# A change to a kernel

A Trainium2 kernel in raw Bass. Each change is traced through the code before it is run; then its result is given, and at the end why.

## The inputs

The reference program's inputs, by name, type and shape:

~~~text
x: float32 [32, 128, 128]
ctx_1024: float32 [32, 128, 128]
mask_BxS2_if1: int32 [32, 128]
L0_attn_W_in: float32 [128, 512]
L0_attn_conv_w: float32 [256, 1, 4]
L0_attn_conv_b: float32 [256]
L0_attn_W_x: float32 [256, 96]
L0_attn_W_dt: float32 [64, 256]
L0_attn_b_dt: float32 [256]
L0_attn_W_out: float32 [256, 128]
L0_attn_A_log: float32 [256, 16]
L0_attn_D: float32 [256]
L0_xattn_Wq: float32 [128, 128]
L0_xattn_Wk: float32 [128, 128]
L0_xattn_Wv: float32 [128, 128]
L0_xattn_Wo: float32 [128, 128]
L0_xattn_bo: float32 [128]
L0_ffn_gate_w: float32 [8, 128]
L0_ffn_w1: float32 [8, 512, 128]
L0_ffn_w2: float32 [8, 128, 512]
L0_ffn_w3: float32 [8, 512, 128]
~~~

## The kernel

This version passes the check below. Parts that the changes do not touch are left out, as marked.

~~~python
import concourse.bass as bass
from concourse import mybir
from contextlib import ExitStack
F32 = mybir.dt.float32
BF16 = mybir.dt.bfloat16
I32 = mybir.dt.int32
U32 = mybir.dt.uint32
ALU = mybir.AluOpType
ACT = mybir.ActivationFunctionType
AX = mybir.AxisListType
P = 128
B, L, D = 32, 128, 128
S = 4
G = B // S
T = S * L
DIN, NST, DTR, KCONV = 256, 16, 64, 4
H, HD = 16, 8
AHEAD = 3
E, F = 8, 512
FC = F // P
STRIDE = B * L + P
NT = (2 * B * L + E * (P - 1)) // P + 1
NT += -NT % 4
EPS = 1e-5
NEG = -1e30
RESET = 1e25
ROUTER_LINKS = 21
def build(nc, a, out):
    ctx = ExitStack()
    with ctx:
        def sb(name, shape, dt=F32):
            return ctx.enter_context(nc.sbuf_tensor(name, shape, dt))
        def sem(name):
            return ctx.enter_context(nc.semaphore(name))
# ... lines 35 to 82 left out
        du = sb("du", [P, 2, T])
# ... lines 84 to 89 left out
        sx = sb("sx", [P, S, D])
        stats = sb("stats", [P, S, 6])
        mv = sb("mv", [P, S, 2])
        lnv = sb("lnv", [P, S])
        rstd = sb("rstd", [P, S])
# ... lines 95 to 135 left out
        posf = sb("posf", [P, S, 2])
        pos = sb("pos", [P, S, 2], I32)
        posf_all = sb("posf_all", [P, B, 2])
        idxf_all = sb("idxf_all", [P, B, 2])
        shift = sb("shift", [P, E])
        part = sb("part", [P, B, 2])
        pos_all = sb("pos_all", [P, B, 2], I32)
        tail_f = sb("tail_f", [P, E])
        tail_i = sb("tail_i", [P, E], I32)
        pcol = sb("pcol", [P, 1])
        erow = sb("erow", [P, E])
        cnt = sb("cnt", [P, E])
        k128 = sb("k128", [P, B])
        full = u[:, 0:2, :].rearrange("p h t -> p (h t)")[:, 0:(E) * B].rearrange("p (a b) -> p a b", b=B)
        ntile = sb("ntile", [P, E])
        ones8 = sb("ones8", [P, E])
        cum = sb("cum", [P, E])
        lastt = sb("lastt", [1, 1])
        jrow = sb("jrow", [1, NT + 4])
        jc = sb("jc", [1, NT + 4])
        ind = sres[0:1, 0:2, :].rearrange("p h t -> p (h t)")[:, 0:(NT + 4) * E].rearrange("p (a b) -> p a b", b=E)
        jump = sb("jump", [1, E])
        wsum = yg[0:1, 0:2, :].rearrange("p h t -> p (h t)")[:, 0:(NT + 4) * E].rearrange("p (a b) -> p a b", b=E)
        t_e = sb("t_e", [1, NT + 4])
        t_row = sb("t_row", [1, NT + 4])
        t_tmp = sb("t_tmp", [1, NT + 4])
        table = sb("table", [1, 2, NT + 4], I32)
        xs = qk[:, 0, :].rearrange("p (b d) -> p b d", b=4)
        xsT = qk[:, 1, 0:2 * P].rearrange("p (b n) -> p b n", b=2)
        sl = zabs
        gg = zpos
        gT = delta[:, :, :].rearrange("p b (c n) -> p b c n", c=FC)
        ys = aoT[:, 0:2 * D].rearrange("p (b d) -> p b d", b=2)
        idx = sb("idx", [P, 2 * S], I32)
        yk = du[:, :, :].rearrange("p k (s d) -> p (k s) d", s=S)
        acc = sx
        fin = x1
        bank = [ctx.enter_context(nc.psum_tensor(f"bank{i}", [P, 512], F32)) for i in (0, 1)]
        quad = ctx.enter_context(nc.psum_tensor("quad", [P, 4, 512], F32))
        bank += [quad[:, i] for i in range(4)]
        pair = ctx.enter_context(nc.psum_tensor("pair", [P, 2, 512], F32))
        bank += [pair[:, i] for i in range(2)]
        bank = [b if i > 1 else b[:, :] for i, b in enumerate(bank)]
        y_ps = quad[:, 2:4]
        xg = nc.dram_tensor("xg", (E * STRIDE, D), F32, kind="Internal").ap()
        yl = nc.dram_tensor("yl", (NT * P, D), F32, kind="Internal").ap()
        names = """passed w_load w13_load pool_const dve_const act_const
        x_load ctx_load mask_load w2_load xT_ps xT_sb conv_ps res_ps u_sb sres_sb bc_ps dtl_ps bc_hi bc_res1 bc_mid_s bc3_sb dtl_sb
        z_ps zabs_sb zexp_sb softp delta_sb du_sb delta_set
        b_ps b_sb bu_sb a_ps h_sb c_ps hc_sb y_sum yg_sb o_ps
        ln_sum ln_stat ln_var ln_log ln_rstd x1_sb x1b_sb x1T_ps x1T_sb cT_ps cT_sb proj_ps v_ps v_sb rot_sb qk_sb k_heads_sb
        pad_sb mask_sb s_ps s_max s_neg p_sb rden_sb pn_sb pT_ps pT_sb pv_ps ao_own_sb aoT_sb wo_ps
        x2_sb x2T_ps x2T_sb lg_ps route gexp_sb rank_ps pos_sb scat x2_sent
        tail tail_scat table_sb table_link
        xs_load0 xs_load1 xs_load2 xs_load3 xsT_ps xsT_sb up_ps silu_sb gate_sb gT_ps gT_sb y_ps_s y_sb y_store0 y_store1
        idx_sb gath acc_s f_sum f_stat f_var f_log f_rstd fin_sb fin_store""".split()
        s = {n: sem(n) for n in names}
        xr = a["x"].rearrange("(g s) t d -> g t s d", s=S)
        cr = a["ctx_1024"].rearrange("(g s) t d -> g t s d", s=S)
        mr = a["mask"].rearrange("(g t) -> g t", t=T)
        outr = out.rearrange("(g s) t d -> g t s d", s=S)
        block = ctx.enter_context(nc.Block())
        W_LOADS = []
        def load(dst, src):
            W_LOADS.append((dst, src))
        load(w_in[:, :], a["W_in"])
        load(conv_taps, a["conv_w"].partition_broadcast(P))
        load(conv_b[:, :], a["conv_b"])
        load(w_dtl[:, :, :], a["W_x"][:, :, 0:DTR])
        for r in range(3):
            load(w_bc[:, :, r, :], a["W_x"][:, :, DTR:DTR + 2 * NST])
        load(w_dt[:, :], a["W_dt"])
        load(b_dt[:, :], a["b_dt"])
        load(w_out[:, :, :], a["W_out"])
        load(a_log[:, :, :], a["A_log"])
        load(d_col[:, :], a["D"])
        for dst, n in ((wqT, "WqT"), (wqrT, "WqrT"), (wkT, "WkT"), (wkrT, "WkrT"), (wvT, "WvT"), (woT, "WoT")):
            load(dst[:, :], a[n])
        load(bo_b[:, :], a["bo"].partition_broadcast(P))
        load(rope[:, :, :], a["rope"])
        load(gate_wT[:, :], a["gate_wT"])
        NW = len(W_LOADS)
        def early(eng, which):
            for n in which.split():
                eng.sem_inc(s[n], 16 if n in ("y_store0", "y_store1", "fin_store") else 1)
        def plain(eng):
            eng.sem_inc(s["passed"], 1)
        @block.sync
        def _(sp):
            early(sp, "y_store0 y_store1 fin_store")
            sp.dma_start(xn[:, :, :], xr[0]).then_inc(s["x_load"], 16)
            for dst, src in W_LOADS:
                sp.dma_start(dst, src).then_inc(s["w_load"], 16)
            def group_in(g, dst, src, count):
                sp.dma_start(dst[:, :, :], src[bass.ds(g, 1)].rearrange("g t s d -> (g t) s d")).then_inc(s[count], 16)
            def mask_in(g):
                sp.dma_start(mask_b[:, :], mr[bass.ds(g, 1)].rearrange("a t -> (a t)").partition_broadcast(P)).then_inc(s["mask_load"], 16)
            group_in(0, cn, cr, "ctx_load")
            mask_in(0)
            for dst, src in ((w1, a["w1T"]), (w3, a["w3T"])):
                sp.dma_start(dst[:, :, :], src).then_inc(s["w13_load"], 16)
            with sp.Fori(0, G - 1) as g:
                sp.wait_ge(s["cT_ps"], g + 1)
                plain(sp)
                group_in(g + 1, cn, cr, "ctx_load")
                sp.wait_ge(s["ln_sum"], 1 + g * 2 + 1)
                plain(sp)
                group_in(g + 1, xn, xr, "x_load")
                sp.wait_ge(s["pad_sb"], 1 + g + 1)
                plain(sp)
                mask_in(g + 1)
            sp.wait_ge(s["pv_ps"], G * 4 * S)
            sp.dma_start(w2, a["w2T"]).then_inc(s["w2_load"], 16)
            sp.wait_ge(s["table_sb"], 1)
            sp.wait_ge(s["scat"], G * 2 * S * 16)
            sp.wait_ge(s["tail_scat"], E * 16)
            def rows_in(j, b):
                r = sp.value_load(table[0:1, 1, bass.ds(j, 1)], min_val=0, max_val=E * STRIDE - P)
                sp.dma_start(xs[:, b, :], xg[bass.ds(r, P), :]).then_inc(s[f"xs_load{b}"], 16)
            for j in range(3):
                rows_in(j, j)
            with sp.Fori(0, NT // 4) as it:
                for b in range(4):
                    j = it * 4 + b
                    sp.wait_ge(s["xsT_ps"], 1 + j)
                    plain(sp)
                    rows_in(j + 3, (b + 3) % 4)
                    sp.wait_ge(s["y_sb"], 1 + j + 1)
                    plain(sp)
                    sp.dma_start(yl[bass.ds(j * P, P), :], ys[:, b % 2, :]).then_inc(s[f"y_store{b % 2}"], 16)
            with sp.Fori(0, G) as g:
                sp.wait_ge(s["fin_sb"], g * S + S)
                plain(sp)
                sp.dma_start(outr[bass.ds(g, 1)].rearrange("g t s d -> (g t) s d"), fin[:, :, :]).then_inc(s["fin_store"], 16)
            sp.wait_ge(s["fin_store"], 16 + 16 * G)
        @block.gpsimd
        def _(pool):
# ... lines 273 to 275 left out
            def link(ins):
                cs[0] += 1
                ins.then_inc(s["pool_const"], 1)
                pool.wait_ge(s["pool_const"], cs[0])
# ... lines 280 to 293 left out
            link(g_.memset(ones8[:, :], 1.0))
            link(g_.iota(iota8[:, :], pattern=[[1, E]], base=0, channel_multiplier=0, allow_small_or_imprecise_dtypes=True))
            link(g_.iota(base[:, :], pattern=[[STRIDE, E]], base=0, channel_multiplier=0, allow_small_or_imprecise_dtypes=True))
            link(g_.iota(erow[:, :], pattern=[[STRIDE, E]], base=0, channel_multiplier=0, allow_small_or_imprecise_dtypes=True))
            link(g_.iota(pcol[:, :], pattern=[[1, 1]], base=0, channel_multiplier=1, allow_small_or_imprecise_dtypes=True))
            link(g_.iota(k128[:, :], pattern=[[P, B]], base=0, channel_multiplier=0, allow_small_or_imprecise_dtypes=True))
            link(g_.iota(jrow[:, :], pattern=[[1, NT + 4]], base=0, channel_multiplier=0, allow_small_or_imprecise_dtypes=True))
            def work(g):
                pool.wait_ge(s["softp"], g + 1)
                pool.wait_ge(s["a_ps"], 1 + g * 2 * NST)
                g_.tensor_tensor(delta[:, :, :], zpos[:, :, :], zabs[:, :, :], ALU.add).then_inc(s["delta_sb"], 1)
                pool.wait_ge(s["delta_sb"], 1 + g + 1)
                g_.tensor_tensor(du[:, :, :], delta[:, :, :], u[:, :, :], ALU.mult).then_inc(s["du_sb"], 1)
                pool.wait_ge(s["du_sb"], g + 1)
                plain(pool)
                for h in range(2):
                    last = g_.memset(delta[:, h, :].rearrange("p (s t) -> p s t", s=S)[:, :, 0:1], RESET)
                    last.then_inc(s["delta_set"], 1)
                for n in range(NST):
                    pool.wait_ge(s["b_sb"], 1 + g * NST + n + 1)
                    pool.wait_ge(s["h_sb"], 1 + g * 2 * NST + max(0, 2 * n - 2))
                    g_.tensor_tensor(bu[:, n % 2], du[:, :, :], b_row[:, n % (AHEAD + 1), :].unsqueeze(1).broadcast_to((P, 2, T)),
                                     ALU.mult).then_inc(s["bu_sb"], 1)
                pool.wait_ge(s["mask_load"], g * 16 + 16)
                plain(pool)
                g_.tensor_scalar(pad[:, :], mask_b[:, :], 0.0, NEG, ALU.is_equal, ALU.mult).then_inc(s["pad_sb"], 1)
                pool.wait_ge(s["pad_sb"], 1 + g + 1)
# ... lines 321 to 325 left out
                    g_.tensor_tensor(qk[:, i, :], rot[:, 2 * i, :], rot[:, 2 * i + 1, :], ALU.add).then_inc(s["qk_sb"], 1)
                pool.wait_ge(s["x1_sb"], g * S + S)
                pool.wait_ge(s["ln_sum"], 1 + g * 2)
                g_.tensor_tensor(x1b[:, :, :], x1[:, :, :], bo_b[:, :].unsqueeze(1).broadcast_to((P, S, D)), ALU.add).then_inc(s["x1b_sb"], 1)
            def scatter(g):
                pool.wait_ge(s["pos_sb"], 1 + g + 1)
                plain(pool)
                for t in range(S):
                    for k in range(2):
                        pool.indirect_dma_start(xg[:, :], bass.IndirectOffsetOnAxis(ap=pos[:, t, k:k + 1], axis=0),
                                                x2[:, t, :], None).then_inc(s["scat"], 16)
                pool.wait_ge(s["scat"], (g + 1) * 2 * S * 16)
                pool.sem_inc(s["x2_sent"], 1)
            work(0)
            with pool.Fori(1, G) as g:
                work(g)
                scatter(g - 1)
            scatter(G - 1)
            pool.wait_ge(s["tail"], 2)
            for e in range(E):
                pool.indirect_dma_start(xg[:, :], bass.IndirectOffsetOnAxis(ap=tail_i[:, e:e + 1], axis=0),
                                        zrow[:, :], None).then_inc(s["tail_scat"], 16)
            for b in range(2):
                pool.wait_ge(s[f"y_store{b}"], 16 + NT // 2 * 16)
            with pool.Fori(0, G) as g:
                pool.wait_ge(s["idx_sb"], g + 1)
                pool.wait_ge(s["acc_s"], 1 + g * 2 * S)
                plain(pool)
                for i in range(2 * S):
                    pool.indirect_dma_start(yk[:, i, :], None, yl[:, :], bass.IndirectOffsetOnAxis(ap=idx[:, i:i + 1], axis=0)).then_inc(s["gath"], 16)
        @block.scalar
        def _(act):
            A = nc.scalar.activation
            early(act, "a_ps b_sb")
            act.wait_ge(s["w_load"], 16 * NW)
            act.wait_ge(s["pool_const"], 17)
            A(a_neg[:, :, :], a_log[:, :, :], ACT.Exp).then_inc(s["act_const"], 1)
            act.wait_ge(s["dve_const"], 9)
            def x_in(m):
                act.wait_ge(s["xT_ps"], m + 1)
                A(xT[:, :, KCONV - 1:], bank[7].rearrange("p (s t) -> p s t", s=S), ACT.Copy).then_inc(s["xT_sb"], 1)
            def silus(m):
                nc.scalar.preload_act_table_set("silu_and_others")
                for h in range(2):
                    act.wait_ge(s["conv_ps"], m * 2 + h + 1)
                    A(u[:, h, :], bank[h], ACT.Silu, bias=conv_b[:, h:h + 1]).then_inc(s["u_sb"], 1)
                for h in range(2):
                    act.wait_ge(s["res_ps"], m * 2 + h + 1)
                    A(sres[:, h, :], bank[6 + h], ACT.Silu).then_inc(s["sres_sb"], 1)
                nc.scalar.preload_act_table_set("natural_log_exp_and_others")
            def bc_hi(m):
                act.wait_ge(s["bc_ps"], m + 1)
                A(bc3[:, :], bank[0][0:96, :], ACT.Copy).then_inc(s["bc_hi"], 1)
                act.wait_ge(s["dtl_ps"], m + 1)
                A(dtl[:, :], bank[1][0:DTR, :], ACT.Copy).then_inc(s["dtl_sb"], 1)
            def bc_middle(m):
                act.wait_ge(s["bc_res1"], m + 1)
                A(bc_mid[:, :], bc_rest[:, :], ACT.Copy).then_inc(s["bc_mid_s"], 1)
            def step_parts(m):
                act.wait_ge(s["delta_sb"], 1 + m)
                for h in range(2):
                    act.wait_ge(s["z_ps"], m * 2 + h + 1)
                    A(zabs[:, h, :], bank[6 + h], ACT.Abs, bias=b_dt[:, h:h + 1]).then_inc(s["zabs_sb"], 1)
                    A(zpos[:, h, :], bank[6 + h], ACT.Relu, bias=b_dt[:, h:h + 1]).then_inc(s["zabs_sb"], 1)
            def step_exp(m):
                act.wait_ge(s["zabs_sb"], m * 4 + 4)
                A(zabs[:, :, :], zabs[:, :, :], ACT.Exp, scale=-1.0).then_inc(s["zexp_sb"], 1)
            def step_log(m):
                act.wait_ge(s["zexp_sb"], m + 1)
                A(zabs[:, :, :], zabs[:, :, :], ACT.Ln, bias=one_col[:, :]).then_inc(s["softp"], 1)
            def group(g, last):
                def b_out(n):
                    act.wait_ge(s["b_ps"], g * NST + n + 1)
                    act.wait_ge(s["bu_sb"], 1 + g * NST + max(0, n - AHEAD))
                    A(b_row[:, n % (AHEAD + 1), :], bank[n % 2], ACT.Copy).then_inc(s["b_sb"], 1)
# ... lines 401 to 411 left out
                def ln_scale(k):
                    act.wait_ge(s["ln_var"], g * 2 + k + 1)
                    A(lnv[:, :], mv[:, :, 1], ACT.Ln, bias=eps_col[:, :]).then_inc(s["ln_log"], 1)
                    act.wait_ge(s["ln_log"], g * 2 + k + 1)
                    A(rstd[:, :], lnv[:, :], ACT.Exp, scale=-0.5).then_inc(s["ln_rstd"], 1)
                def exps(t, k):
                    act.wait_ge(s["s_neg"], g * 8 + 2 * t + k + 1)
                    if t >= 2:
                        act.wait_ge(s["pT_ps"], g * 16 + 4 * (t - 2) + 2 * k + 2)
                    for h in range(8 * k, 8 * k + 8):
                        c, j = divmod(h, 4)
                        last = A(prob[:, t % 2, c, j, :], bank[2 + c][:, j * L:(j + 1) * L], ACT.Exp, bias=nmax[:, t % 2, h:h + 1],
                                 accum_out=den[:, t % 2, h:h + 1])
                    last.then_inc(s["p_sb"], 1)
                def pT_out(t, c):
                    act.wait_ge(s["pT_ps"], g * 16 + 4 * t + c + 1)
                    A(pT[:, c % 2], bank[6 + c % 2].rearrange("p (j q) -> p j q", j=4), ACT.Copy).then_inc(s["pT_sb"], 1)
# ... lines 429 to 455 left out
                act.wait_ge(s["x2T_ps"], g + 1)
                A(x2T[:, :], bank[0], ACT.Copy).then_inc(s["x2T_sb"], 1)
                act.wait_ge(s["route"], 1 + g * ROUTER_LINKS + 12)
                A(gexp[:, :, :, :], gap[:, :, :, :], ACT.Exp, scale=-1.0).then_inc(s["gexp_sb"], 1)
            x_in(0)
            silus(0)
            bc_hi(0)
            bc_middle(0)
            step_parts(0)
            step_exp(0)
            step_log(0)
            with act.Fori(0, G - 1) as g:
                group(g, False)
            group(G - 1, True)
            def x_out(j, b):
                act.wait_ge(s["xsT_ps"], 1 + j + 1)
                A(xsT[:, b, :], bank[7][:, b * P:(b + 1) * P], ACT.Copy).then_inc(s["xsT_sb"], 1)
            def silu(j, b):
                act.wait_ge(s["up_ps"], 1 + 2 * j + 1)
                A(sl[:, b, :], bank[b], ACT.Silu).then_inc(s["silu_sb"], 1)
            nc.scalar.preload_act_table_set("silu_and_others")
            x_out(0, 0)
            x_out(1, 1)
            silu(0, 0)
            with act.Fori(0, NT // 2) as it:
                for b in range(2):
                    j = it * 2 + b
                    act.wait_ge(s["gT_ps"], j + 1)
                    A(gT[:, b], bank[4 + b].rearrange("p (c n) -> p c n", c=FC), ACT.Copy).then_inc(s["gT_sb"], 1)
                    x_out(j + 2, b)
                    silu(j + 1, 1 - b)
            with act.Fori(0, G) as g:
                act.wait_ge(s["f_var"], g + 1)
                A(lnv[:, :], mv[:, :, 1], ACT.Ln, bias=eps_col[:, :]).then_inc(s["f_log"], 1)
                act.wait_ge(s["f_log"], g + 1)
                A(rstd[:, :], lnv[:, :], ACT.Exp, scale=-0.5).then_inc(s["f_rstd"], 1)
        @block.vector
        def _(dve):
            v_ = nc.vector
            TT = v_.tensor_tensor
            early(dve, "ln_sum h_sb hc_sb acc_s route pos_sb gate_sb y_sb")
            dve.wait_ge(s["w_load"], 16 * NW)
            dve.wait_ge(s["pool_const"], 17)
            v_.tensor_copy(identb[:, :], ident[:, :]).then_inc(s["dve_const"], 1)
            v_.tensor_reduce(out=hot[:, :], in_=ident[:, :].rearrange("p (h d) -> p h d", h=H), axis=AX.X, op=ALU.add).then_inc(s["dve_const"], 1)
            TT(w_conv[:, :, :], conv_taps, w_in[:, 0:DIN].unsqueeze(1).broadcast_to((P, KCONV, DIN)), ALU.mult).then_inc(s["dve_const"], 1)
            for h in range(2):
                last = v_.tensor_scalar(d_diag[:, h, :], ident[:, :], d_col[:, h:h + 1], None, ALU.mult)
            last.then_inc(s["dve_const"], 1)
            v_.tensor_reduce(out=sel32[:, :], in_=ident[0:96, 0:96].rearrange("p (r j) -> p j r", r=3), axis=AX.X, op=ALU.add).then_inc(s["dve_const"], 1)
            dve.wait_ge(s["dve_const"], 5)
            v_.tensor_reduce(out=own[:, :], in_=hot[:, :].rearrange("p (c j) -> p j c", c=4), axis=AX.X, op=ALU.add).then_inc(s["dve_const"], 1)
            v_.tensor_copy(sel[:, :, :], sel32[:, :].unsqueeze(2).broadcast_to((96, 2 * NST, P))).then_inc(s["dve_const"], 1)
            dve.wait_ge(s["act_const"], 1)
            v_.tensor_scalar(a_neg[:, :, :], a_neg[:, :, :], -1.0, None, ALU.mult).then_inc(s["dve_const"], 1)
            v_.tensor_scalar(jump[:, :], erow[0:1, :], 1.0, None, ALU.mult).then_inc(s["dve_const"], 1)
            dve.wait_ge(s["dve_const"], 9)
            def layer_norm(src, res, dst, g, k, names, per):
# ... lines 514 to 516 left out
                for t in range(S):
                    last = v_.bn_stats(stats[:, t, :], sx[:, t, :])
                last.then_inc(s[n_stat], 1)
                dve.wait_ge(s[n_stat], g * per + k + 1)
                plain(dve)
                for t in range(S):
                    last = v_.bn_aggr(mv[:, t, :], stats[:, t, :])
                last.then_inc(s[n_var], 1)
                dve.wait_ge(s[n_rstd], g * per + k + 1)
                for t in range(S):
                    v_.tensor_scalar(dst[:, t, :], sx[:, t, :], mv[:, t, 0:1], rstd[:, t:t + 1], ALU.subtract, ALU.mult).then_inc(s[n_out], 1)
            def bc_residue(m):
                dve.wait_ge(s["bc_hi"], m + 1)
                TT(bc_rest[:, :], bank[0][0:96, :], bc3[:, :], ALU.subtract).then_inc(s["bc_res1"], 1)
            def bc_low(m):
                dve.wait_ge(s["bc_mid_s"], m + 1)
                TT(bc3[64:96, :], bc_rest[64:96, :], bc_mid[64:96, :], ALU.subtract).then_inc(s["bc3_sb"], 1)
                v_.tensor_copy(bc3[32:64, :], bc_mid[32:64, :]).then_inc(s["bc3_sb"], 1)
            def group(g, last):
                def times_c(n):
                    dve.wait_ge(s["h_sb"], 1 + g * 2 * NST + 2 * n + 2)
                    dve.wait_ge(s["c_ps"], g * NST + n + 1)
                    dve.wait_ge(s["y_sum"], 1 + g * NST + max(0, n - 1))
                    TT(hc[:, n % 2], hst[:, n % 2], bank[2 + n % 2].unsqueeze(1).broadcast_to((P, 2, T)), ALU.mult).then_inc(s["hc_sb"], 1)
# ... lines 541 to 561 left out
                for j in range(4):
                    v_.tensor_scalar(k_heads[:, j, :], qk[:, 1, :], own[:, j:j + 1], None, ALU.mult).then_inc(s["k_heads_sb"], 1)
                def maxima(t, k):
                    sc = quad[:, 2 * k:2 * k + 2].rearrange("p c (j m) -> p (c j) m", j=4)
                    hs = slice(8 * k, 8 * k + 8)
                    dve.wait_ge(s["s_ps"], 1 + g * 8 + 2 * t + k + 1)
                    v_.tensor_reduce(out=smax[:, t % 2, hs], in_=sc, axis=AX.X, op=ALU.max).then_inc(s["s_max"], 1)
                    dve.wait_ge(s["s_max"], g * 8 + 2 * t + k + 1)
                    v_.tensor_scalar(nmax[:, t % 2, hs], smax[:, t % 2, hs], -1.0, None, ALU.mult).then_inc(s["s_neg"], 1)
                def normed(t, k):
                    hs = slice(8 * k, 8 * k + 8)
                    dve.wait_ge(s["p_sb"], g * 8 + 2 * t + k + 1)
                    v_.reciprocal(rden[:, t % 2, hs], den[:, t % 2, hs]).then_inc(s["rden_sb"], 1)
                    dve.wait_ge(s["rden_sb"], g * 8 + 2 * t + k + 1)
                    pr = prob[:, t % 2, 2 * k:2 * k + 2].rearrange("p c j m -> p (c j) m")
                    TT(pr, pr, rden[:, t % 2, hs].unsqueeze(2).broadcast_to((P, 8, L)), ALU.mult).then_inc(s["pn_sb"], 1)
                def own_heads(t):
                    dve.wait_ge(s["pv_ps"], g * 4 * S + 4 * t + 4)
                    TT(ao_own[:, t % 2], bank[t % 2].rearrange("p (j q) -> p j q", j=4), own[:, :].unsqueeze(2).broadcast_to((P, 4, L)),
                       ALU.mult).then_inc(s["ao_own_sb"], 1)
                    dve.wait_ge(s["ao_own_sb"], g * S + t + 1)
                    v_.tensor_reduce(out=aoT[:, t * L:(t + 1) * L], in_=ao_own[:, t % 2].rearrange("p j q -> p q j"), axis=AX.X,
                                     op=ALU.add).then_inc(s["aoT_sb"], 1)
# ... lines 585 to 608 left out
                def link(ins):
                    c[0] += 1
                    ins.then_inc(s["route"], 1)
                    dve.wait_ge(s["route"], 1 + g * ROUTER_LINKS + c[0])
                def both(x):
                    return x.unsqueeze(2).broadcast_to((P, S, 2, E))
# ... lines 615 to 617 left out
                link(v_.tensor_copy(lg[:, :, :], bank[1][:, 0:S * E].rearrange("p (s e) -> p s e", s=S)))
                plain(dve)
                for t in range(S):
                    end = v_.max(m8[:, t, :], lg[:, t, :])
                link(end)
                plain(dve)
                for t in range(S):
                    end = v_.max_index(i8[:, t, :], m8[:, t, :], lg[:, t, :])
                link(end)
                link(v_.tensor_copy(idxf[:, :, :], i8[:, :, 0:2]))
                link(TT(oh[:, :, :, :], iota8[:, :].unsqueeze(1).unsqueeze(1).broadcast_to((P, S, 2, E)),
# ... lines 629 to 633 left out
                link(TT(gap[:, :, :, :], mm, both(lg[:, :, :]), ALU.subtract))
                link(v_.tensor_scalar(thr[:, :, :, :], fac[:, :, :, :], 0.02, None, ALU.mult))
                link(TT(keep[:, :, :, :], thr[:, :, :, :], gap[:, :, :, :], ALU.is_ge))
                c[0] = 12
                link(TT(keep[:, :, 1, :], keep[:, :, 1, :], oh[:, :, 0, :], ALU.is_gt))
                dve.wait_ge(s["gexp_sb"], g + 1)
                link(v_.tensor_scalar(gexp[:, :, :, :], gexp[:, :, :, :], 1.0, None, ALU.min))
                link(TT(gexp[:, :, :, :], gexp[:, :, :, :], keep[:, :, :, :], ALU.mult))
                link(v_.tensor_reduce(out=gsum[:, :, :], in_=gexp[:, :, :, :], axis=AX.X, op=ALU.add))
                link(v_.reciprocal(gates_all[:, bass.ds(g * S, S), :], gsum[:, :, :]))
                dve.wait_ge(s["rank_ps"], g + 1)
                rk = bank[7][:, 0:(S + 1) * E].rearrange("p (s e) -> p s e", e=E)
                link(TT(rank[:, :, :], rk[:, 0:S, :], base[:, :].unsqueeze(1).broadcast_to((P, S, E)), ALU.add))
                link(TT(base[:, :], base[:, :], rk[:, S, :], ALU.add))
                link(TT(prk[:, :, :, :], both(rank[:, :, :]), oh[:, :, :, :], ALU.mult))
                link(v_.tensor_reduce(out=posf[:, :, :], in_=prk[:, :, :, :], axis=AX.X, op=ALU.add))
                assert c[0] == ROUTER_LINKS
                v_.tensor_copy(posf_all[:, bass.ds(g * S, S), :], posf[:, :, :])
                v_.tensor_copy(idxf_all[:, bass.ds(g * S, S), :], idxf[:, :, :])
                v_.tensor_copy(pos[:, :, :], posf[:, :, :]).then_inc(s["pos_sb"], 1)
            bc_residue(0)
            bc_low(0)
            with dve.Fori(0, G - 1) as g:
                group(g, False)
            group(G - 1, True)
            v_.tensor_scalar(tail_f[:, :], base[:, :], pcol[:, 0:1], None, ALU.add).then_inc(s["tail"], 1)
            dve.wait_ge(s["tail"], 1)
            v_.tensor_copy(tail_i[:, :], tail_f[:, :]).then_inc(s["tail"], 1)
            k = [0]
            def tlink(ins):
                k[0] += 1
                ins.then_inc(s["table_link"], 1)
                dve.wait_ge(s["table_link"], k[0])
            N2 = NT + 4
            tlink(TT(cnt[:, :], base[:, :], erow[:, :], ALU.subtract))
            tlink(TT(full[:, :, :], cnt[:, :].unsqueeze(2).broadcast_to((P, E, B)), k128[:, :].unsqueeze(1).broadcast_to((P, E, B)), ALU.is_gt))
            tlink(v_.tensor_reduce(out=ntile[:, :], in_=full[:, :, :], axis=AX.X, op=ALU.add))
            tlink(v_.tensor_tensor_scan(cum[:, :], ones8[:, :], ntile[:, :], 0.0, ALU.mult, ALU.add))
            tlink(v_.tensor_scalar(lastt[:, :], cum[0:1, E - 1:E], -1.0, None, ALU.add))
            tlink(v_.tensor_scalar(jc[:, :], jrow[:, :], lastt[:, 0:1], None, ALU.min))
            tlink(TT(ind[:, :, :], jc[:, :].unsqueeze(2).broadcast_to((1, N2, E)), cum[0:1, :].unsqueeze(1).broadcast_to((1, N2, E)), ALU.is_ge))
            tlink(v_.tensor_reduce(out=t_e[:, :], in_=ind[:, :, :], axis=AX.X, op=ALU.add))
            tlink(v_.tensor_scalar(jump[:, :], ntile[0:1, :], float(-P), float(STRIDE), ALU.mult, ALU.add))
            tlink(TT(wsum[:, :, :], ind[:, :, :], jump[:, :].unsqueeze(1).broadcast_to((1, N2, E)), ALU.mult))
            tlink(v_.tensor_reduce(out=t_row[:, :], in_=wsum[:, :, :], axis=AX.X, op=ALU.add))
            tlink(v_.tensor_scalar(t_tmp[:, :], jc[:, :], float(P), None, ALU.mult))
            tlink(TT(t_row[:, :], t_row[:, :], t_tmp[:, :], ALU.add))
            tlink(v_.tensor_copy(table[:, 0, :], t_e[:, :]))
            v_.tensor_copy(table[:, 1, :], t_row[:, :]).then_inc(s["table_sb"], 1)
            tlink(TT(shift[:, :], cum[:, :], ntile[:, :], ALU.subtract))
            tlink(v_.tensor_scalar(shift[:, :], shift[:, :], float(P), None, ALU.mult))
            tlink(TT(shift[:, :], shift[:, :], erow[:, :], ALU.subtract))
            for e in range(E):
                tlink(v_.tensor_scalar(part[:, :, :], idxf_all[:, :, :], float(e), shift[:, e:e + 1], ALU.is_equal, ALU.mult))
                tlink(TT(posf_all[:, :, :], posf_all[:, :, :], part[:, :, :], ALU.add))
            tlink(v_.tensor_copy(pos_all[:, :, :], posf_all[:, :, :]))
            def gate(j, b):
                dve.wait_ge(s["up_ps"], 1 + 2 * j + 2)
                dve.wait_ge(s["silu_sb"], j + 1)
                TT(gg[:, b, :], sl[:, b, :], bank[2 + b], ALU.mult).then_inc(s["gate_sb"], 1)
            gate(0, 0)
            with dve.Fori(0, NT // 2) as it:
                for b in range(2):
                    j = it * 2 + b
                    gate(j + 1, 1 - b)
                    dve.wait_ge(s["y_ps_s"], j + 1)
                    dve.wait_ge(s[f"y_store{b}"], 16 + it * 16)
                    v_.tensor_copy(ys[:, b, :], bank[6][:, b * P:(b + 1) * P]).then_inc(s["y_sb"], 1)
            with dve.Fori(0, G) as g:
                v_.tensor_copy(idx[:, :].rearrange("p (s k) -> p s k", s=S), pos_all[:, bass.ds(g * S, S), :]).then_inc(s["idx_sb"], 1)
                dve.wait_ge(s["gath"], (g + 1) * 2 * S * 16)
                for k in range(2):
                    for t in range(S):
                        src = x2_all[:, bass.ds(g * S + t, 1), :].rearrange("p a d -> p (a d)") if k == 0 else acc[:, t, :]
                        v_.scalar_tensor_tensor(acc[:, t, :], yk[:, 2 * t + k, :],
                                                gates_all[:, bass.ds(g * S + t, 1), k], src, ALU.mult, ALU.add).then_inc(s["acc_s"], 1)
                    dve.wait_ge(s["acc_s"], 1 + g * 2 * S + (k + 1) * S)
                dve.wait_ge(s["fin_store"], 16 + g * 16)
                for t in range(S):
                    last = v_.bn_stats(stats[:, t, :], acc[:, t, :])
                last.then_inc(s["f_stat"], 1)
                dve.wait_ge(s["f_stat"], g + 1)
                plain(dve)
                for t in range(S):
                    last = v_.bn_aggr(mv[:, t, :], stats[:, t, :])
                last.then_inc(s["f_var"], 1)
                dve.wait_ge(s["f_rstd"], g + 1)
                for t in range(S):
                    v_.tensor_scalar(fin[:, t, :], acc[:, t, :], mv[:, t, 0:1], rstd[:, t:t + 1], ALU.subtract, ALU.mult).then_inc(s["fin_sb"], 1)
        @block.tensor
        def _(pe):
            MM = nc.tensor.matmul
            TR = nc.tensor.transpose
            early(pe, "s_ps xsT_ps up_ps y_sum")
            pe.wait_ge(s["w_load"], 16 * NW)
            pe.wait_ge(s["dve_const"], 9)
            def x_t(m):
                pe.wait_ge(s["x_load"], m * 16 + 16)
                for t in range(S):
                    last = TR(bank[7][:, t * L:(t + 1) * L], xn[:, t, :], ident[:, :])
                last.then_inc(s["xT_ps"], 1)
            def conv(m):
                pe.wait_ge(s["xT_sb"], m + 1)
                for h in range(2):
                    for k in range(KCONV):
                        last = MM(bank[h].rearrange("p (s t) -> p s t", s=S), w_conv[:, k, h * P:(h + 1) * P], xT[:, :, k:k + L],
                                  start=(k == 0), stop=(k == KCONV - 1))
                    last.then_inc(s["conv_ps"], 1)
            def res(m):
                for h in range(2):
                    MM(bank[6 + h].rearrange("p (s t) -> p s t", s=S), w_in[:, DIN + h * P:DIN + (h + 1) * P], xT[:, :, KCONV - 1:],
                       start=True, stop=True).then_inc(s["res_ps"], 1)
            def bc_dtl(m):
                pe.wait_ge(s["u_sb"], m * 2 + 2)
                for h in range(2):
                    last = MM(bank[0][0:96, :], w_bc[:, h].rearrange("p r n -> p (r n)"), u[:, h, :], start=(h == 0), stop=(h == 1))
                last.then_inc(s["bc_ps"], 1)
                for h in range(2):
                    last = MM(bank[1][0:DTR, :], w_dtl[:, h, :], u[:, h, :], start=(h == 0), stop=(h == 1))
                last.then_inc(s["dtl_ps"], 1)
            def steps(m):
                pe.wait_ge(s["dtl_sb"], m + 1)
                pe.wait_ge(s["sres_sb"], m * 2 + 2)
                for h in range(2):
                    MM(bank[6 + h], w_dt[:, h * P:(h + 1) * P], dtl[:, :], start=True, stop=True).then_inc(s["z_ps"], 1)
            def group(g, final):
                for h in range(2):
                    MM(bank[4 + h], d_diag[:, h, :], u[:, h, :], start=True, stop=False, skip_group_check=True)
                pe.wait_ge(s["bc3_sb"], g * 2 + 2)
                def row_b(n):
                    pe.wait_ge(s["b_sb"], 1 + g * NST + max(0, n - 1))
                    MM(bank[n % 2], sel[:, n, :], bc3[:, :], start=True, stop=True).then_inc(s["b_ps"], 1)
                def row_c(n):
                    pe.wait_ge(s["hc_sb"], 1 + g * NST + max(0, n - 1))
                    MM(bank[2 + n % 2], sel[:, NST + n, :], bc3[:, :], start=True, stop=True).then_inc(s["c_ps"], 1)
                for n in range(AHEAD + 1):
                    row_b(n)
                row_c(0)
                for n in range(NST):
# ... lines 773 to 777 left out
                    for h in range(2):
                        last = MM(bank[4 + h], ident[:, :], hc[:, n % 2, h, :], start=False, stop=(n == NST - 1), skip_group_check=True)
                    last.then_inc(s["y_sum"], 1)
                pe.wait_ge(s["yg_sb"], g + 1)
# ... lines 782 to 789 left out
                pe.wait_ge(s["cT_sb"], g + 1)
                MM(bank[4], wkT[:, :], cT[:, :], start=True, stop=True).then_inc(s["proj_ps"], 1)
                MM(bank[5], wkrT[:, :], cT[:, :], start=True, stop=True).then_inc(s["proj_ps"], 1)
                for t in range(S):
                    last = MM(bank[6][:, t * D:(t + 1) * D], cT[:, t * L:(t + 1) * L], wvT[:, :], start=True, stop=True)
                last.then_inc(s["v_ps"], 1)
                pe.wait_ge(s["x1_sb"], g * S + S)
# ... lines 797 to 801 left out
                pe.wait_ge(s["x1T_sb"], g + 1)
                MM(bank[2], wqT[:, :], x1T[:, :], start=True, stop=True).then_inc(s["proj_ps"], 1)
                MM(bank[3], wqrT[:, :], x1T[:, :], start=True, stop=True).then_inc(s["proj_ps"], 1)
                if not final:
                    conv(g + 1)
# ... lines 807 to 810 left out
                def scores(t, k):
                    if t:
                        pe.wait_ge(s["p_sb"], g * 8 + 2 * (t - 1) + k + 1)
                    for c in (2 * k, 2 * k + 1):
                        o = bank[2 + c].rearrange("p (j m) -> p j m", j=4)
                        MM(o, identb[:, :], mbias[:, t, :].unsqueeze(1).broadcast_to((P, 4, L)), start=True, stop=False)
                        r = slice(32 * c, 32 * c + 32)
                        last = MM(o, qk[r, 0, t * L:(t + 1) * L], k_heads[r, :, t * L:(t + 1) * L], start=False, stop=True)
                    last.then_inc(s["s_ps"], 1)
                def head_t(t, c):
                    pe.wait_ge(s["pn_sb"], g * 8 + 2 * t + c // 2 + 1)
                    if 4 * t + c >= 2:
                        pe.wait_ge(s["pT_sb"], g * 16 + 4 * t + c - 1)
                    for j in range(4):
                        last = TR(bank[6 + c % 2][:, j * L:(j + 1) * L], prob[:, t % 2, c, j, :], ident[:, :])
                    last.then_inc(s["pT_ps"], 1)
                def head_v(t, c):
                    pe.wait_ge(s["pT_sb"], g * 16 + 4 * t + c + 1)
                    if c == 0 and t >= 2:
                        pe.wait_ge(s["ao_own_sb"], g * S + t - 1)
                    r = slice(32 * c, 32 * c + 32)
                    MM(bank[t % 2][r, :], v[:, t, r], pT[:, c % 2].rearrange("p j q -> p (j q)"), start=True, stop=True).then_inc(s["pv_ps"], 1)
                pe.wait_ge(s["k_heads_sb"], g * 4 + 4)
                scores(0, 0)
# ... lines 835 to 855 left out
                for t in range(S):
                    last = MM(bank[2][:, t * D:(t + 1) * D], aoT[:, t * L:(t + 1) * L], woT[:, :], start=True, stop=True)
                last.then_inc(s["wo_ps"], 1)
                pe.wait_ge(s["x2_sb"], g * S + S)
# ... lines 860 to 863 left out
                for t in range(S):
                    last = MM(bank[1][:, t * E:(t + 1) * E], x2T[:, t * L:(t + 1) * L], gate_wT[:, :], start=True, stop=True)
                last.then_inc(s["lg_ps"], 1)
                pe.wait_ge(s["route"], 1 + g * ROUTER_LINKS + 7)
                for t in range(S + 1):
# ... lines 869 to 871 left out
                    if t < S:
                        last = MM(o, tri[:, :], ohb[:, t, :], start=(t == 0), stop=True)
                last.then_inc(s["rank_ps"], 1)
            x_t(0)
# ... lines 876 to 879 left out
            pe.wait_ge(s["zabs_sb"], 4)
            with pe.Fori(0, G - 1) as g:
                group(g, False)
            group(G - 1, True)
            def rows_t(j, b, turn, load):
                pe.wait_ge(s[f"xs_load{load}"], turn * 16 + 16)
                pe.wait_ge(s["xsT_sb"], j)
                TR(bank[7][:, b * P:(b + 1) * P], xs[:, load, :], ident[:, :]).then_inc(s["xsT_ps"], 1)
            def up(j, b):
                e = pe.value_load(table[0:1, 0, bass.ds(j, 1)], min_val=0, max_val=E - 1)
                pe.wait_ge(s["xsT_sb"], j + 1)
                MM(bank[b], xsT[:, b, :], w1[:, bass.ds(e, 1), :].rearrange("p a f -> p (a f)"), start=True, stop=True).then_inc(s["up_ps"], 1)
                MM(bank[2 + b], xsT[:, b, :], w3[:, bass.ds(e, 1), :].rearrange("p a f -> p (a f)"), start=True, stop=True).then_inc(s["up_ps"], 1)
            def gated_t(j, b):
                pe.wait_ge(s["gate_sb"], 1 + j + 1)
                for c in range(FC):
                    last = TR(bank[4 + b][:, c * P:(c + 1) * P], gg[:, b, c * P:(c + 1) * P], ident[:, :])
                last.then_inc(s["gT_ps"], 1)
            def down(j, b):
                e = pe.value_load(table[0:1, 0, bass.ds(j, 1)], min_val=0, max_val=E - 1)
                pe.wait_ge(s["gT_sb"], j + 1)
                pe.wait_ge(s["y_sb"], 1 + j)
                for c in range(FC):
                    last = MM(bank[6][:, b * P:(b + 1) * P], gT[:, b, c, :], w2[:, bass.ds(e, 1), c, :].rearrange("p a d -> p (a d)"),
                              start=(c == 0), stop=(c == FC - 1))
                last.then_inc(s["y_ps_s"], 1)
            pe.wait_ge(s["table_sb"], 1)
            pe.wait_ge(s["w13_load"], 32)
            pe.wait_ge(s["w2_load"], 16)
            rows_t(0, 0, 0, 0)
            rows_t(1, 1, 0, 1)
            up(0, 0)
            gated_t(0, 0)
            with pe.Fori(0, NT // 4) as it:
                for b in range(4):
                    j = it * 4 + b
                    rows_t(j + 2, b % 2, it + (b + 2) // 4, (b + 2) % 4)
                    up(j + 1, 1 - b % 2)
                    down(j, b % 2)
                    gated_t(j + 1, 1 - b % 2)
def kernel(**inputs):
    import numpy as np
    import concourse.bacc as bacc
    from concourse import mybir as mb
    from concourse.bass_utils import run_bass_kernel_spmd as run
    c = np.ascontiguousarray
    i = {k.replace("L0_attn_", "").replace("L0_xattn_", "").replace("L0_ffn_", ""): np.asarray(v) for k, v in inputs.items()}
    def halves(w):
        return c(np.moveaxis(w.reshape((2, 128) + w.shape[1:]), 0, 1))
    swap = np.arange(128).reshape(64, 2)[:, ::-1].reshape(128)
    theta = (1.0 / np.float32(10000.0) ** (np.arange(0, HD, 2, dtype=np.float32) / np.float32(HD))).astype(np.float32)
    ang = (np.arange(L, dtype=np.float32)[:, None] * theta[None, :]).astype(np.float32)
    cos = np.repeat(np.tile(np.cos(ang).T, (H, 1)), 2, axis=0)
    sin = np.repeat(np.tile(np.sin(ang).T, (H, 1)), 2, axis=0)
    sin[0::2] *= -1
    scale = np.float32(1.0 / np.sqrt(np.float32(HD)))
    rope = np.stack([cos * scale, sin * scale, cos, sin], axis=1).astype(np.float32)
    arrays = {
        "x": c(i["x"]), "ctx_1024": c(i["ctx_1024"]), "mask": c(i["mask_BxS2_if1"].reshape(-1)),
        "W_in": c(i["W_in"]), "conv_w": c(i["conv_w"][:, 0, :].T), "conv_b": halves(i["conv_b"]),
        "W_x": halves(i["W_x"]), "W_dt": c(i["W_dt"]), "b_dt": halves(i["b_dt"]), "W_out": halves(i["W_out"]),
        "A_log": halves(i["A_log"]), "D": halves(i["D"]),
        "WqT": c(i["Wq"].T), "WqrT": c(i["Wq"].T[:, swap]),
        "WkT": c(i["Wk"].T), "WkrT": c(i["Wk"].T[:, swap]),
        "WvT": c(i["Wv"].T), "WoT": c(i["Wo"].T), "bo": c(i["bo"]), "rope": c(rope),
        "gate_wT": c(i["gate_w"].T), "w1T": c(i["w1"].transpose(2, 0, 1)), "w3T": c(i["w3"].transpose(2, 0, 1)),
        "w2T": c(i["w2"].transpose(2, 0, 1).reshape(FC, P, E, D).transpose(1, 2, 0, 3)),
    }
    nc = bacc.Bacc("TRN2", target_bir_lowering=False, num_devices=1)
    aps = {k: nc.dram_tensor(f"in_{k}", v.shape, mb.dt.from_np(v.dtype), kind="ExternalInput").ap() for k, v in arrays.items()}
    o = nc.dram_tensor("out_0", (B, L, D), mb.dt.float32, kind="ExternalOutput").ap()
    build(nc, aps, o)
    r = run(nc, [{f"in_{k}": v for k, v in arrays.items()}], core_ids=[0])
    return r.results[0]["out_0"]
~~~

## The check

Each version is built for the chip and then run in the instruction-level simulator with its race detector on. The run must end, and the outputs must be finite and agree with the reference within bounds. A version can fail by a data race, a semaphore race, a deadlock, NaN or inf, wrong values, a read of memory that it has not written, or a refusal by the build. The simulator fills memory that was never written with NaN and refuses most reads of bytes that still belong to an earlier tile. The race detector takes semaphore waits and drains, with what follows from them, as order. Queue order serves between TensorE's matmuls and transposes, except in the row-tile case below; on another engine it does not order a compute instruction's write after an earlier compute instruction's read, whatever the distance. It also counts as data races, when nothing orders them, two engines on one PSUM bank and 32-partition quadrant, reads included; two matmuls from different row tiles of one tiling mode into one bank and quadrant; and two Pool instructions in which different Q7 cores both read or both write the same 16 partitions, the cores being counted from each operand's start partition. A wait on an engine's compute instruction covers its earlier compute instructions. Most reads of SBUF or PSUM bytes last written under another tensor's name are refused, padding included.

## Change 1, to the kernel above

~~~diff
--- before.py
+++ after.py
@@ -166,8 +166,8 @@
         gg = zpos
         gT = delta[:, :, :].rearrange("p b (c n) -> p b c n", c=FC)
         ys = aoT[:, 0:2 * D].rearrange("p (b d) -> p b d", b=2)
-        idx = sb("idx", [P, 2 * S], I32)
-        yk = du[:, :, :].rearrange("p k (s d) -> p (k s) d", s=S)
+        idx = sb("idx", [P, 2, 2 * S], I32)
+        yk = [x[:, :, :].rearrange("p k (s d) -> p (k s) d", s=S) for x in (du, u)]
         acc = sx
         fin = x1
         bank = [ctx.enter_context(nc.psum_tensor(f"bank{i}", [P, 512], F32)) for i in (0, 1)]
@@ -188,7 +188,7 @@
         x2_sb x2T_ps x2T_sb lg_ps route gexp_sb rank_ps pos_sb scat x2_sent
         tail tail_scat table_sb table_link
         xs_load0 xs_load1 xs_load2 xs_load3 xsT_ps xsT_sb up_ps silu_sb gate_sb gT_ps gT_sb y_ps_s y_sb y_store0 y_store1
-        idx_sb gath acc_s f_sum f_stat f_var f_log f_rstd fin_sb fin_store""".split()
+        idx_sb gath0 gath1 acc_s f_sum f_stat f_var f_log f_rstd fin_sb fin_store""".split()
         s = {n: sem(n) for n in names}
         xr = a["x"].rearrange("(g s) t d -> g t s d", s=S)
         cr = a["ctx_1024"].rearrange("(g s) t d -> g t s d", s=S)
@@ -347,12 +347,13 @@
                                         zrow[:, :], None).then_inc(s["tail_scat"], 16)
             for b in range(2):
                 pool.wait_ge(s[f"y_store{b}"], 16 + NT // 2 * 16)
-            with pool.Fori(0, G) as g:
-                pool.wait_ge(s["idx_sb"], g + 1)
-                pool.wait_ge(s["acc_s"], 1 + g * 2 * S)
-                plain(pool)
-                for i in range(2 * S):
-                    pool.indirect_dma_start(yk[:, i, :], None, yl[:, :], bass.IndirectOffsetOnAxis(ap=idx[:, i:i + 1], axis=0)).then_inc(s["gath"], 16)
+            with pool.Fori(0, G // 2) as it:
+                for b in range(2):
+                    pool.wait_ge(s["idx_sb"], 2 * it + b + 1)
+                    plain(pool)
+                    for i in range(2 * S):
+                        pool.indirect_dma_start(yk[b][:, i, :], None, yl[:, :],
+                                                bass.IndirectOffsetOnAxis(ap=idx[:, b, i:i + 1], axis=0)).then_inc(s[f"gath{b}"], 16)
         @block.scalar
         def _(act):
             A = nc.scalar.activation
@@ -477,13 +478,16 @@
             x_out(0, 0)
             x_out(1, 1)
             silu(0, 0)
+            act.wait_ge(s["up_ps"], 1 + 2)
+            x_out(2, 0)
+            silu(1, 1)
             with act.Fori(0, NT // 2) as it:
                 for b in range(2):
                     j = it * 2 + b
                     act.wait_ge(s["gT_ps"], j + 1)
                     A(gT[:, b], bank[4 + b].rearrange("p (c n) -> p c n", c=FC), ACT.Copy).then_inc(s["gT_sb"], 1)
-                    x_out(j + 2, b)
-                    silu(j + 1, 1 - b)
+                    x_out(j + 3, 1 - b)
+                    silu(j + 2, b)
             with act.Fori(0, G) as g:
                 act.wait_ge(s["f_var"], g + 1)
                 A(lnv[:, :], mv[:, :, 1], ACT.Ln, bias=eps_col[:, :]).then_inc(s["f_log"], 1)
@@ -692,34 +696,45 @@
                 dve.wait_ge(s["silu_sb"], j + 1)
                 TT(gg[:, b, :], sl[:, b, :], bank[2 + b], ALU.mult).then_inc(s["gate_sb"], 1)
             gate(0, 0)
+            gate(1, 1)
             with dve.Fori(0, NT // 2) as it:
                 for b in range(2):
                     j = it * 2 + b
-                    gate(j + 1, 1 - b)
+                    gate(j + 2, b)
                     dve.wait_ge(s["y_ps_s"], j + 1)
                     dve.wait_ge(s[f"y_store{b}"], 16 + it * 16)
                     v_.tensor_copy(ys[:, b, :], bank[6][:, b * P:(b + 1) * P]).then_inc(s["y_sb"], 1)
-            with dve.Fori(0, G) as g:
-                v_.tensor_copy(idx[:, :].rearrange("p (s k) -> p s k", s=S), pos_all[:, bass.ds(g * S, S), :]).then_inc(s["idx_sb"], 1)
-                dve.wait_ge(s["gath"], (g + 1) * 2 * S * 16)
+            def indices(g, b):
+                v_.tensor_copy(idx[:, b, :].rearrange("p (s k) -> p s k", s=S), pos_all[:, bass.ds(g * S, S), :]).then_inc(s["idx_sb"], 1)
+            def combine(g, b, turn, more):
+                if more:
+                    indices(g + 1, 1 - b)
+                dve.wait_ge(s[f"gath{b}"], (turn + 1) * 2 * S * 16)
                 for k in range(2):
                     for t in range(S):
                         src = x2_all[:, bass.ds(g * S + t, 1), :].rearrange("p a d -> p (a d)") if k == 0 else acc[:, t, :]
-                        v_.scalar_tensor_tensor(acc[:, t, :], yk[:, 2 * t + k, :],
+                        v_.scalar_tensor_tensor(acc[:, t, :], yk[b][:, 2 * t + k, :],
                                                 gates_all[:, bass.ds(g * S + t, 1), k], src, ALU.mult, ALU.add).then_inc(s["acc_s"], 1)
                     dve.wait_ge(s["acc_s"], 1 + g * 2 * S + (k + 1) * S)
                 dve.wait_ge(s["fin_store"], 16 + g * 16)
                 for t in range(S):
-                    last = v_.bn_stats(stats[:, t, :], acc[:, t, :])
-                last.then_inc(s["f_stat"], 1)
+                    end = v_.bn_stats(stats[:, t, :], acc[:, t, :])
+                end.then_inc(s["f_stat"], 1)
                 dve.wait_ge(s["f_stat"], g + 1)
                 plain(dve)
                 for t in range(S):
-                    last = v_.bn_aggr(mv[:, t, :], stats[:, t, :])
-                last.then_inc(s["f_var"], 1)
+                    end = v_.bn_aggr(mv[:, t, :], stats[:, t, :])
+                end.then_inc(s["f_var"], 1)
                 dve.wait_ge(s["f_rstd"], g + 1)
                 for t in range(S):
                     v_.tensor_scalar(fin[:, t, :], acc[:, t, :], mv[:, t, 0:1], rstd[:, t:t + 1], ALU.subtract, ALU.mult).then_inc(s["fin_sb"], 1)
+                dve.wait_ge(s["fin_sb"], g * S + S)
+            indices(0, 0)
+            with dve.Fori(0, G // 2 - 1) as it:
+                for b in range(2):
+                    combine(2 * it + b, b, it, True)
+            combine(G - 2, 0, G // 2 - 1, True)
+            combine(G - 1, 1, G // 2 - 1, False)
         @block.tensor
         def _(pe):
             MM = nc.tensor.matmul
@@ -909,14 +924,16 @@
             rows_t(0, 0, 0, 0)
             rows_t(1, 1, 0, 1)
             up(0, 0)
+            rows_t(2, 0, 0, 2)
+            up(1, 1)
             gated_t(0, 0)
             with pe.Fori(0, NT // 4) as it:
                 for b in range(4):
                     j = it * 4 + b
-                    rows_t(j + 2, b % 2, it + (b + 2) // 4, (b + 2) % 4)
-                    up(j + 1, 1 - b % 2)
+                    rows_t(j + 3, 1 - b % 2, it + (b + 3) // 4, (b + 3) % 4)
+                    up(j + 2, b % 2)
+                    gated_t(j + 1, 1 - b % 2)
                     down(j, b % 2)
-                    gated_t(j + 1, 1 - b % 2)
 def kernel(**inputs):
     import numpy as np
     import concourse.bacc as bacc
~~~

### Trace

**Step 1. Inventory.**
- Views: `idx` becomes [P, 2, 8] I32; `yk` becomes a list of views over `du` and `u`.
- Semaphores: `gath` becomes `gath0` and `gath1`.
- Pool: the gather loop runs G//2 trips of two. It waits only on `idx_sb`, and the `acc_s` wait goes.
- ACT: the prologue gains a wait `up_ps` >= 3, `x_out(2, 0)` and `silu(1, 1)`. The loop runs `x_out(j + 3, 1 - b)` and `silu(j + 2, b)`.
- DVE, experts: `gate(1, 1)` is added and the loop uses `gate(j + 2, b)`.
- DVE, combine: indices are issued one group ahead, a `fin_sb` wait is added, and two groups are peeled.
- PE: `rows_t(2,...)` and `up(1, 1)` join the prologue. The loop is `rows_t(j+3)`, `up(j+2)`, `gated_t(j+1)`, `down(j)`. Banks 0 to 7, `xs`, `xsT`, `gg`, `gT` and `table` are touched.

**Step 2. Shapes and names.** G = 8. `yk[1]` is `u` viewed as [P, 8, 128], since 2*512 = 8*128. The `u` declaration is left out, but the Pool multiply with `du` gives it two halves of T. `idx[:, b, i:i+1]` is [P, 1]. `idx` grows by 32 bytes per partition. One semaphore is added to the 110 named. The gathers write `u` under its own tensor, so the name rule holds when DVE reads it. The indirect DMA stays on Pool.

**Step 3. Tile counts.** (8192 + 1016)//128 + 1 = 72, so NT = 72 and the table has 76 columns. The last PE trip, j = 71, runs `rows_t(74)`, `up(73)`, `gated_t(72)` and `down(71)`. Column 73 is in range. SP already loads up to `rows_in(74)`. For j=71, `it` is 17 and b is 3, so the slot is (3+3)%4 = 2 and the turn is 18: the wait is 19*16. Slot 2 receives 2, 6, ..., 74, which is 19 loads. For b=0 the slot is 3 at turn `it` (tile 4it+3); for b=1 it is slot 0 at turn it+1 (tile 4it+4). All agree.

**Step 4. Deadlock, first trips?** PE prologue: `rows_t(0)`, `rows_t(1)` (`xsT_sb` >= 1), `up(0)`, `rows_t(2)` (`xsT_sb` >= 2), `up(1)` (>= 2). ACT has done `x_out(0)` and `x_out(1)`, so these run. ACT then needs `up_ps` >= 3, which is the early one plus `up(0)`. `x_out(2)` needs `xsT_ps` >= 4, the early one plus three. `silu(1)` needs `up_ps` >= 4. `gated_t(0)` needs `gate_sb` >= 2, met by `gate(0)`.
Trip 0: `rows_t(3)` and `up(2)` need `xsT_sb` >= 3, met. `gated_t(1)` needs `gate(1)`, which needs `up_ps` >= 5 and `silu_sb` >= 2, met. `down(0)` needs the gT copy 0, met after `gated_t(0)`. It does not depend on anything PE issues later.

**Step 5. Deadlock, middle and last trips?** `rows_t(j+3)` needs a load SP issues after `y_sb` >= 1+j, the copy of j-1. That copy follows `down(j-1)` and `gate(j+1)`; `up(j+1)`, `rows_t(j+2)` and `gated_t(j-1)` were all issued by PE by trip j-1. `silu(j+1)` runs in ACT trip j-1 behind `x_out(j+2)`, whose transpose was issued in PE trip j-1. No cycle. At the end, `x_out(74)` waits for 76 = 1+75 transposes, `silu(73)` for `up_ps` 148 of 149, and `gate(73)` for 149 and `silu_sb` 74 = 2+72. `gated_t(72)` waits for `gate_sb` 74 = 1+73. The totals close.

**Step 6. Can `up(j+2, b)` overwrite banks b and 2+b before their readers end?** `gated_t(j)` precedes it on PE and waited `gate_sb` >= j+2, so `gate(j)` is done, which had waited `silu_sb` >= j+1. Both readers are covered. For `up(1)`, banks 1 and 3 have their first expert use. `table_sb` covers earlier DVE reads, and `xsT_sb` >= 2 covers earlier ACT ones.

**Step 7. Is `xsT[:, 1-b]` still read when `x_out(j+3)` writes it?** Its reader is `up(j+1)`. ACT waited `gT_ps` >= j+1, from `gated_t(j)`. That transpose is now issued after `up(j+1)`: in the prologue after `up(1)`, in trip j-1 after `up(j+1)`. The Trainium skill's TensorE page states that matmuls complete in program order. For `x_out(2, 0)` the added wait `1 + 2` covers both matmuls of `up(0)`.

**Step 8. Moving `gated_t` before `down`.** Bank 4+(1-b) was last read by the gT copy of j-1. `down(j-1)`, in the previous trip, waited `gT_sb` >= j, so that copy is done. ACT overwriting `gT[:, b]` for tile j needs `down(j-2)` finished: `gated_t(j)` is issued in trip j-1, after trip j-2's `down(j-2)`, and ACT waits for it. This order has one trip less margin than before, but is sufficient.

**Step 9. `gg` and `sl`.** `gate(j+2, b)` overwrites `gg` read by `gated_t(j)`. It waits for `up(j+2)`, issued after that transpose. `silu(j+2, b)` overwrites `sl` read by `gate(j)`. ACT's `gT_ps` >= j+1 implies `gated_t(j)`, which waited for `gate(j)`. Covered.

**Step 10. Banks 6 and 7.** `rows_t(j)` waits for every ACT copy through j-1, so PE and ACT never share bank 7. `down(j)` waits `y_sb` >= 1+j, so the DVE copy of j-1 has left bank 6. `ys` reuse still waits on `y_store{b}`. `xs` slot (j+3)%4 held tile j-1; SP waits `xsT_ps` >= 1+j, hence its transpose ended.

**Step 11. Does dropping `acc_s` on Pool let a gather overwrite `yk[b]` under its reader?** Gather g+2 needs `idx_sb` = g+3, raised by `indices(g+2)` in `combine(g+1)`. Before that, `combine(g)` waited `acc_s` >= 1+8g+8, so all reads of `yk[b]` ended. Gather 0 writes `du` after `idx_sb`, as DVE is then through the groups. Gather 1 writes `u`: `full`'s DVE reads were each waited for through `table_link`, and PE's reads precede matmuls DVE waited on. The Pool reads feed `du_sb`, on which Pool waits. Some of group's readers are left out, but they lie before this phase. The expert views use `qk`, `zabs`, `zpos`, `delta` and `aoT`, not `u`.

**Step 12. Index slots and gather counts.** `indices(g+1, 1-b)` overwrites the slot read by gather g-1, whose full 128 increments `combine(g-1)` waited for. `gath0` for g = 0, 2, 4, 6 waits 128, 256, 384, 512; the next gather on that semaphore cannot start before the current wait passed, since its indices come later. The Trainium skill's DMA page warns about two in-flight DMAs on one semaphore with a partial wait; here each wait needs all eight. `gath0` and `gath1` overlap but are separate. Pool's last wait is `idx_sb` >= 8, and eight indices are issued.

**Step 13. Combine state.** Early indices remove the old coverage of the fin reads through `idx_sb` and the gather. Do `acc` and `mv` get overwritten under them? The added `dve.wait_ge(s["fin_sb"], g * S + S)` closes this, and ACT's next `rstd` write follows a later `f_var`. `fin` reuse waits `fin_store` >= 16+16g. The three loop trips cover groups 0 to 5; groups 6 and 7 have turn 3, `more` True then False.

**Step 14. Weighing.** No fault was found. The riskiest new access is the gather into `u` running ahead of the combine. It is closed by the `acc_s` waits that precede the next `indices`, with the DVE waits on PE behind them. In the expert loop the tightest is `gT`, closed by `gated_t(j)` following `down(j-2)`. The forecast is a pass, with residual risk in the left-out lines.

Verdict before the run: it passes the check (chance of passing: 90 in 100).

### Result

The version passed the check.

## Why change 1 passed

A near version failed with a data race:

~~~text
RaceCondition: Single-core race (core 0)
WRITE(sx) without proper synchronization with prior op READ(sx) which is DVE instruction #1460, but this WRITE is only synchronized with DVE instructions through #1459.
Prior Instruction I-2762 : DVE TensorScalarPtr wait:S[f_rstd]>=R[DVE_tmp_2629] out=[dt.float32@x1_set:[[512, 128], [1, 128]]] in=[dt.float32@sx_set:[[512, 128], [1, 128]], dt.float32@mv_set:[[8, 128], [1, 1]], dt.float32@rstd_set:[[4, 128], [1, 1]]] op0=AluOpType.subtract reverse0=False op1=AluOpType.mult reverse1=False apply_transpose=False is_tensor_scalar_addr=False is_scalar_tensor_tensor=False is_tensor_tensor_scan=False negate_second_output=False  update:S[fin_sb]++1
[cut]
~~~

From that version to this one:

~~~diff
--- before.py
+++ after.py
@@ -729,4 +729,5 @@
                 for t in range(S):
                     v_.tensor_scalar(fin[:, t, :], acc[:, t, :], mv[:, t, 0:1], rstd[:, t:t + 1], ALU.subtract, ALU.mult).then_inc(s["fin_sb"], 1)
+                dve.wait_ge(s["fin_sb"], g * S + S)
             indices(0, 0)
             with dve.Fori(0, G // 2 - 1) as it:
~~~

The easiest place to break is `acc`, a view of `sx`, between two groups. In the kernel before the change, the `idx` copy stood after the previous group's `fin` writes. DVE then waited on `gath`, and Pool gathered only after `idx_sb`. A wait on an engine's compute instruction covers its earlier compute instructions, so the gather wait also covered the four `tensor_scalar` reads of `acc`.

Change 1 issues `indices(g + 1, 1 - b)` before those reads, so the next gather wait no longer covers them. The first `scalar_tensor_tensor` of the next group writes `acc` again. The added `dve.wait_ge(s["fin_sb"], g * S + S)` restores the order: each group raises `fin_sb` by 4.

The near version lacks only that line. Its message names a WRITE(sx) against READ(sx) by DVE instruction #1460, a subtract and multiply updating `fin_sb`, with order only through #1459. Likely #1459 is the last `bn_aggr`, covered by the `f_rstd` wait, and #1460 the first `fin` instruction.

The deciding rule comes from the check: queue order on DVE does not order a write after an earlier read. The gathers into `yk[b]` are safe without Pool's `acc_s` wait because `indices(g+2)` follows `combine(g)`'s wait for 1 + 8g + 8.

On a chip. No chip run of this version is shown, and a pass in the simulator leaves that open.

The trace in hindsight. The forecast was right. Step 13 decided it: it saw that early indices remove the cover that came "through `idx_sb` and the gather", and closed it with the `fin_sb` wait that the near version lacks. Step 14 ranked the gather into `u` as riskiest, while the near run broke on `sx`. The recounted values hold: 75 transposes plus the early one give 76, `up_ps` ends at 149, `silu_sb` at 74, and each gather turn adds 128. Step 11 rests partly on left-out group readers, as it says; the pass settles that doubt for the checker only, and likewise the deadlock doubts of steps 4 and 5.

To carry over. When an index or request instruction is moved ahead of a group's last reads, check which later waits had covered those reads through it. If no other wait still covers them, a buffer rewritten on the same DVE queue then needs a wait that covers those reads, such as one on the readers' semaphore, or an explicit drain.
